# Reordering of the per-batch software pipeline on all compute engines, with the first half of the V split moved from GpSimd to VectorE

A Trainium2 kernel in raw Bass, reviewed for correctness before it was run.

## The reference

~~~python
import numpy as np
import jax
import jax.numpy as jnp
def _softmax(x, axis=-1):
    return jax.nn.softmax(x, axis=axis)
def _gelu(x):
    return jax.nn.gelu(x, approximate=True)
def _silu(x):
    return jax.nn.silu(x)
def _sigmoid(x):
    return jax.nn.sigmoid(x)
def _layernorm(x, axis=-1, eps=1e-05):
    m = jnp.mean(x, axis=axis, keepdims=True)
    v = jnp.var(x, axis=axis, keepdims=True)
    return (x - m) / jnp.sqrt(v + eps)
def _scatter_add(tgt, idx, src, axis=0):
    return tgt.at[idx].add(src)
def _segment_sum(src, seg, n):
    return jax.ops.segment_sum(src, seg, n)
kernel_name = 'mk_xattn_ffn_d1_seqx_r4_cc21e9'
def setup_inputs(seed: int=0):
    np.random.seed(seed)
    _w = jnp.asarray
    def _rec_inputs():
        import jax
        import jax.numpy as jnp
        _rk = jax.random.key(seed)
        x = 7.22e-05 + 1 * jax.random.normal(jax.random.fold_in(_rk, 1), (32, 128, 1024), jnp.float32)
        _lenS = 128 - jax.random.randint(jax.random.fold_in(_rk, 7), (32,), 0, max(1, 128 // 4) + 1, jnp.int32)
        _lenS2 = 128 - jax.random.randint(jax.random.fold_in(_rk, 8), (32,), 0, max(1, 128 // 4) + 1, jnp.int32)
        _ctx_4096P = jax.random.normal(jax.random.fold_in(_rk, 11), (32, 16, 1024), jnp.float32)
        _ctx_4096c = jax.random.dirichlet(jax.random.fold_in(_rk, 511), 0.3 * jnp.ones((16,), jnp.float32), (32, 128))
        _ctx_4096t = jnp.einsum('bsk,bkd->bsd', _ctx_4096c, _ctx_4096P)
        _ctx_4096t = _ctx_4096t * jax.lax.rsqrt(jnp.mean(jnp.square(_ctx_4096t)) + 1e-12) * 0.953939
        ctx_4096 = 4.13588e-05 + 0.999923 * (_ctx_4096t + 0.3 * jax.random.normal(jax.random.fold_in(_rk, 611), (32, 128, 1024), jnp.float32))
        return (x, ctx_4096)
    x, ctx_4096 = _rec_inputs()
    def _L0_xattn_setup():
        import jax, jax.numpy as jnp
        import numpy as np
        HEADS = 8
        WINDOW = 16
        def _pointwise(W, b, t):
            return jnp.einsum('oc,bct->bot', W, t) + b[None, :, None]
        key = jax.random.key(seed)
        ks = jax.random.split(key, 10)
        B, C, T = (4, 128, 1024)
        s = 0.02
        return {'x': jax.random.normal(ks[0], (B, C, T), jnp.float32), 'cond': jax.random.normal(ks[1], (B, C, T), jnp.float32), 'Wq': jax.random.normal(ks[2], (C, C), jnp.float32) * s, 'bq': jnp.zeros((C,), jnp.float32), 'Wk': jax.random.normal(ks[3], (C, C), jnp.float32) * s, 'bk': jnp.zeros((C,), jnp.float32), 'Wv': jax.random.normal(ks[4], (C, C), jnp.float32) * s, 'bv': jnp.zeros((C,), jnp.float32), 'Wo': jax.random.normal(ks[5], (C, C), jnp.float32) * s, 'bo': jnp.zeros((C,), jnp.float32)}
    _L0_xattn_all = _L0_xattn_setup()
    _L0_xattn_in = {k: v for k, v in _L0_xattn_all.items() if k in ('Wq', 'bq', 'Wk', 'bk', 'Wv', 'bv', 'Wo', 'bo')}
    del _L0_xattn_all
    def _L0_ffn_setup():
        import jax, jax.numpy as jnp
        import numpy as np
        N_EXPERTS = 8
        TOP_K = 2
        D_MODEL = 1024
        RANK = 64
        key = jax.random.key(seed)
        k0, k1, k2, k3 = jax.random.split(key, 4)
        inputs = jax.random.normal(k0, (4, 512, D_MODEL), dtype=jnp.float32)
        gate_w = jax.random.normal(k1, (N_EXPERTS, D_MODEL), dtype=jnp.float32) * 0.02
        lora_A = jax.random.normal(k2, (N_EXPERTS, RANK, D_MODEL), dtype=jnp.float32) * 0.02
        lora_B = jax.random.normal(k3, (N_EXPERTS, D_MODEL, RANK), dtype=jnp.float32) * 0.02
        return {'inputs': inputs, 'gate_w': gate_w, 'lora_A': lora_A, 'lora_B': lora_B}
    _L0_ffn_all = _L0_ffn_setup()
    _L0_ffn_in = {k: v for k, v in _L0_ffn_all.items() if k in ('gate_w', 'lora_A', 'lora_B')}
    del _L0_ffn_all
    return {'x': x, 'ctx_4096': ctx_4096, 'L0_xattn_Wq': _L0_xattn_in['Wq'], 'L0_xattn_bq': _L0_xattn_in['bq'], 'L0_xattn_Wk': _L0_xattn_in['Wk'], 'L0_xattn_bk': _L0_xattn_in['bk'], 'L0_xattn_Wv': _L0_xattn_in['Wv'], 'L0_xattn_bv': _L0_xattn_in['bv'], 'L0_xattn_Wo': _L0_xattn_in['Wo'], 'L0_xattn_bo': _L0_xattn_in['bo'], 'L0_ffn_gate_w': _L0_ffn_in['gate_w'], 'L0_ffn_lora_A': _L0_ffn_in['lora_A'], 'L0_ffn_lora_B': _L0_ffn_in['lora_B']}
def reference(x, ctx_4096, L0_xattn_Wq, L0_xattn_bq, L0_xattn_Wk, L0_xattn_bk, L0_xattn_Wv, L0_xattn_bv, L0_xattn_Wo, L0_xattn_bo, L0_ffn_gate_w, L0_ffn_lora_A, L0_ffn_lora_B):
    import jax
    import jax.numpy as jnp
    def _L0_xattn_ref(x, cond, Wq, bq, Wk, bk, Wv, bv, Wo, bo):
        import jax, jax.numpy as jnp
        import numpy as np
        HEADS = 8
        WINDOW = 16
        def _pointwise(W, b, t):
            return jnp.einsum('oc,bct->bot', W, t) + b[None, :, None]
        B, C, T = x.shape
        H, W = (HEADS, WINDOW)
        hd = C // H
        scale = hd ** (-0.5)
        pad_left = W // 2
        pad_right = W - pad_left - 1
        q = _pointwise(Wq, bq, x)
        k = _pointwise(Wk, bk, cond)
        v = _pointwise(Wv, bv, cond)
        k = jnp.pad(k, ((0, 0), (0, 0), (pad_left, pad_right)))
        v = jnp.pad(v, ((0, 0), (0, 0), (pad_left, pad_right)))
        idx = jnp.arange(T)[:, None] + jnp.arange(W)[None, :]
        k_win = k[:, :, idx].reshape(B, H, hd, T, W)
        v_win = v[:, :, idx].reshape(B, H, hd, T, W)
        qh = q.reshape(B, H, hd, T)
        dots = jnp.einsum('bhdt,bhdtw->bhtw', qh, k_win) * scale
        attn = jax.nn.softmax(dots, axis=-1)
        out = jnp.einsum('bhtw,bhdtw->bhdt', attn, v_win)
        out = out.reshape(B, C, T)
        return _pointwise(Wo, bo, out)
    def _L0_ffn_ref(inputs, gate_w, lora_A, lora_B):
        import jax, jax.numpy as jnp
        import numpy as np
        N_EXPERTS = 8
        TOP_K = 2
        D_MODEL = 1024
        RANK = 64
        x = inputs.reshape(-1, inputs.shape[-1])
        T = x.shape[0]
        gate_probs = jax.nn.softmax(x @ gate_w.T, axis=-1)
        weights, sel = jax.lax.top_k(gate_probs, TOP_K)
        weights = weights / jnp.sum(weights, axis=-1, keepdims=True)
        w_full = jnp.zeros((T, N_EXPERTS), dtype=x.dtype).at[jnp.arange(T)[:, None], sel].add(weights)
        out = jnp.zeros((T, D_MODEL), dtype=x.dtype)
        for e in range(N_EXPERTS):
            y = x @ lora_A[e].T @ lora_B[e].T
            out = out + w_full[:, e:e + 1] * y
        return out.reshape(inputs.shape[:-1] + (D_MODEL,))
    x = x + _L0_xattn_ref(_layernorm(x, axis=-1), ctx_4096, L0_xattn_Wq, L0_xattn_bq, L0_xattn_Wk, L0_xattn_bk, L0_xattn_Wv, L0_xattn_bv, L0_xattn_Wo, L0_xattn_bo)
    x = x + _L0_ffn_ref(_layernorm(x, axis=-1), L0_ffn_gate_w, L0_ffn_lora_A, L0_ffn_lora_B)
    return x
_drawn_inputs = setup_inputs
def setup_inputs(seed=0):
    import zlib
    import numpy as np
    out = dict(_drawn_inputs(seed))
    spreads = {'L0_xattn_bq': (0.0, 0.8),
     'L0_xattn_bk': (0.0, 0.8),
     'L0_xattn_bv': (0.0, 0.356),
     'L0_xattn_bo': (0.0, 0.1)}
    factors = {'ctx_4096': 4.123, 'L0_xattn_Wq': 8.0, 'L0_xattn_Wk': 8.0, 'L0_xattn_Wv': 4.117}
    for name, (base, spread) in spreads.items():
        noise = np.random.default_rng([zlib.crc32(name.encode()), seed]).standard_normal(out[name].shape)
        drawn = base * np.exp(spread * noise) if base else spread * noise
        out[name] = jnp.asarray(drawn.astype(out[name].dtype))
    for name, factor in factors.items():
        out[name] = (out[name] * factor).astype(out[name].dtype)
    return out
~~~

## The kernel before

This version passed the check below.

Parts that the change does not touch are left out, as marked.

~~~python
from contextlib import ExitStack
import numpy as np
import concourse.bass as bass
from concourse import mybir
F32 = mybir.dt.float32
F32R = mybir.dt.float32r
BF16 = mybir.dt.bfloat16
U32 = mybir.dt.uint32
ALU = mybir.AluOpType
ACT = mybir.ActivationFunctionType
AX_X = mybir.AxisListType.X
P = 128
T = 1024
BATCHES = 32
HEADS = 8
HD = P // HEADS
WINDOW = 16
PAD_LEFT = WINDOW // 2
QT = 16
KT = 32
TILES = T // QT
CHUNKS = 4
CT = TILES // CHUNKS
CW = CT * KT
HT = TILES // 2
GROUPS = 4
KPAD = T + 2 * PAD_LEFT
PAIRS = 4
PW = P // PAIRS
EXPERTS = 8
RANK = 64
ER = EXPERTS * RANK
FK = T // P
EK = ER // P
HALF = T // 2
ER2 = ER // 2
DW = ER + EXPERTS
D1 = ER2 + EXPERTS
EPS = 1e-5
SCALE = HD ** -0.5
MASKED = -1e30
# ... lines 42 to 55 left out
def build(nc, x, ctx, wqkvo, biases, down_w, up_w, ident_in, masks_in, consts_in, out):
    with ExitStack() as stack:
        def sb(name, shape, dt=F32):
            return stack.enter_context(nc.sbuf_tensor(name, shape, dt))
        def psum(name, cols):
            return stack.enter_context(nc.psum_tensor(name, [P, cols], F32))
        def sem(name):
            return stack.enter_context(nc.semaphore(name))
# ... lines 64 to 163 left out
        def _(sp):
            def load_piece(n):
                source, buffer, _ = pieces[n]
                sp.dma_start(buffer, source).then_inc(weights_in[n], 16)
            def place_q(half):
                w = QT * HT
                for h in range(HEADS):
                    rows = slice(HD * h, HD * (h + 1))
                    sp.dma_start(q_diag[rows, :, h * w:(h + 1) * w],
                                 q_parts[rows, :, half * w:(half + 1) * w]).then_inc(q_placed, 16)
            def place_v():
                w = PW * HT
                for g in range(PAIRS):
                    rows = slice(PW * g, PW * (g + 1))
                    sp.dma_start(v_diag[rows, :, g * w:(g + 1) * w],
                                 v_parts[rows, :, :]).then_inc(v_placed, 16)
            def constants():
                load_piece(0)
# ... lines 182 to 185 left out
            def step(later, ahead, cur, prev, old):
                later_row, ahead_row, prev_row, old_row = (b and b.row(sp) for b in (later, ahead, prev, old))
                if prev:
                    if prev.c >= 2:
                        sp.wait_ge(stored[prev.parity], prev.turn(0))
                    if prev.c <= 1:
                        sp.wait_ge(weights_lo, 5)
                    sp.dma_start(resid[prev.parity], x[prev_row]).then_inc(resid_in[prev.parity], 16)
                if cur:
                    sp.wait_ge(scores_done, cur.count(CHUNKS, 2))
                    place_q(1)
                if ahead:
                    sp.wait_ge(xn_lo, ahead.count(1, 1))
                    sp.dma_start(raw[:], ctx[ahead_row]).then_inc(raw_in, 16)
                    if ahead.c == 0:
                        load_piece(1)
# ... lines 202 to 204 left out
                if cur:
                    if cur.c >= 1:
                        sp.wait_ge(pv_done, cur.count(CHUNKS, 0))
                    else:
                        sp.wait_ge(v_diag_zero, 1)
                    sp.wait_ge(v_part3, cur.count(CHUNKS, 2))
                    place_v()
                if later:
                    if later.c >= 1:
                        sp.wait_ge(ctx_lo, later.count(1, 0))
                    sp.dma_start(raw[:], x[later_row]).then_inc(raw_in, 16)
                    if later.c == 0:
                        constants()
# ... lines 218 to 224 left out
                if cur:
                    sp.wait_ge(pv_done, cur.count(CHUNKS, 2))
                    sp.wait_ge(v_part3, cur.count(CHUNKS, 4))
                    place_v()
                if old:
                    sp.wait_ge(result_done, old.count(2, 2))
                    sp.dma_start(out[old_row], resid[old.parity]).then_inc(stored[old.parity], 16)
            steps(sp, step)
# ... lines 233 to 235 left out
        def _(pe):
            pe.wait_ge(weights_lo, 1)
            pe.wait_ge(masks_ready, 2)
            pe.wait_ge(pads_zero, 4)
# ... lines 240 to 280 left out
            def transposes(bank, source, blocks):
# ... lines 282 to 284 left out
                return last
            def down(n, f):
                lo, hi = ((0, D1), (D1, DW))[n]
                last = product(bank_a[:, n * HALF:n * HALF + hi - lo], mid_split,
                               slice(f * P, (f + 1) * P), down_split,
                               slice(f * DW + lo, f * DW + hi), f == 0, f == FK - 1)
                if f == FK - 1:
                    last.then_inc(down_done, 1)
            def up(n, e):
                last = product(bank_a[:, n * HALF:(n + 1) * HALF], ht_split,
                               slice(e * P, (e + 1) * P), up_split,
                               slice(e * T + n * HALF, e * T + (n + 1) * HALF),
                               e == 0, e == EK - 1)
                if e == EK - 1:
                    last.then_inc(up_done, 1)
            def step(later, ahead, cur, prev, old):
                if cur:
                    if old:
                        pe.wait_ge(x1_done, old.count(2, 2))
                    else:
                        pe.wait_ge(k_out, cur.count(1, 1))
                    for n in range(6):
                        last = project_pass(n, bank_c, 2, src_split)
                    last.then_inc(v_done, 1)
                    pe.wait_ge(k_part3, cur.count(1, 1))
                    pe.wait_ge(q_placed, cur.count(32 * HEADS, 16 * HEADS))
                for m in range(2):
                    if m == 1 and old:
                        pe.wait_ge(xn2_done, old.count(1, 1))
                        if old.c >= 1:
                            pe.wait_ge(result_done, old.count(2, 0))
                        transposes(bank_a, q_xn2, range(0, 4)).then_inc(xt_done, 1)
                        transposes(bank_a, q_xn2, range(4, FK)).then_inc(xt_done, 1)
                    if cur:
                        open_scores(cur, m)
                        for s in range(GROUPS):
                            scores_group(m, s)
                if prev:
                    pe.wait_ge(v_placed, prev.count(32 * PAIRS, 32 * PAIRS))
                if old:
                    pe.wait_ge(xt_hi, old.count(2, 2))
                    pe.wait_ge(xt_lo, old.count(2, 2))
                    if old.c == 0:
                        pe.wait_ge(weights_lo, 5)
                for m in range(2, CHUNKS):
                    if prev:
                        pe.wait_ge(prob_part3, prev.count(CHUNKS, m + 1))
                        pe.wait_ge(attn_done, prev.count(CHUNKS, m - 1))
                    for s in range(GROUPS):
                        if prev:
                            weighted_group(m, s)
                        if old:
                            down(0, (m - 2) * GROUPS + s)
                        if m == 2 and ahead:
                            if s == 0:
                                pe.wait_ge(xn_hi, ahead.count(1, 1))
                                pe.wait_ge(xn_lo, ahead.count(1, 1))
                                if cur:
                                    pe.wait_ge(v_out, cur.count(1, 1))
                            for n in ((0, 1), (2,), (3, 4), (5,))[s]:
                                last = project_pass(n, bank_c, 0, src_split)
                            if s == GROUPS - 1:
                                last.then_inc(q_done, 1)
                if cur:
                    pe.wait_ge(q_placed, cur.count(32 * HEADS, 32 * HEADS))
                for m in range(2, CHUNKS):
                    if cur:
                        open_scores(cur, m)
                    for s in range(GROUPS):
                        if cur:
                            scores_group(m, s)
                        if m == 2 and old:
                            down(1, 2 * s)
                            down(1, 2 * s + 1)
                        if m == 3 and ahead:
                            if s == 0:
                                pe.wait_ge(ctx_hi, ahead.count(1, 1))
                                pe.wait_ge(ctx_lo, ahead.count(1, 1))
                                pe.wait_ge(q_out, ahead.count(1, 1))
                            for n in ((0, 1), (2,), (3, 4), (5,))[s]:
                                last = project_pass(n, bank_c, 1, src_split)
                            if s == GROUPS - 1:
                                last.then_inc(k_done, 1)
                        if m == 3 and s == 2 and old:
                            pe.wait_ge(h_done, old.count(2, 2))
                            transposes(bank_a, h_sb, range(EK)).then_inc(ht_done, 1)
                if cur:
                    pe.wait_ge(v_placed, cur.count(32 * PAIRS, 16 * PAIRS))
                for m in range(2):
                    if cur:
                        pe.wait_ge(prob_part3, cur.count(CHUNKS, m + 1))
                        if cur.c >= 1:
                            pe.wait_ge(attn_done, cur.count(CHUNKS, m - 1))
                    for s in range(GROUPS):
                        if cur:
                            weighted_group(m, s)
                        if m == 0 and s >= 1 and prev:
                            if s == 1:
                                pe.wait_ge(attn_hi, prev.count(1, 1))
                                pe.wait_ge(attn_lo, prev.count(1, 1))
                                if ahead:
                                    pe.wait_ge(k_out, ahead.count(1, 1))
                                elif cur:
                                    pe.wait_ge(v_out, cur.count(1, 1))
                            for n in (2 * s - 2, 2 * s - 1):
                                last = project_pass(n, bank_c, 3, mid_split)
                                if n % 3 == 2:
                                    last.then_inc(o_done, 1)
                        if old:
                            if m == s == 0:
                                pe.wait_ge(ht_hi, old.count(1, 1))
                                pe.wait_ge(ht_lo, old.count(1, 1))
                            up(m, s)
            steps(pe, step)
        @block.scalar
        def _(act):
            def split_hi(n):
                _, exact, parts = pieces[n]
                act.wait_ge(weights_in[n], 16)
                nc.scalar.activation(parts[:, 0, :], exact, ACT.Copy).then_inc(weights_hi, 1)
            split_hi(0)
            act.wait_ge(small_in, 16 * 4)
# ... lines 407 to 409 left out
            def even_heads(b, m):
                act.wait_ge(pv_done, b.count(CHUNKS, m + 1))
                if m == 0 and b.c >= 1:
                    act.wait_ge(attn_lo, b.count(1, 0))
                src = bank_b[2 + m % 2][:].rearrange("p (n h i) -> p n h i", h=2, i=QT)
# ... lines 415 to 417 left out
            def exponentials(cur, m):
                act.wait_ge(shifted, cur.count(CHUNKS, m + 1))
                half = slice(m % 2 * CW, (m % 2 + 1) * CW)
                nc.scalar.activation(prob[:, half], prob[:, half], ACT.Exp).then_inc(exp_done, 1)
            def weights_part1(b, m):
                at = m % 2 * CW
                act.wait_ge(prob_t_done, b.count(CHUNKS, m + 1))
                if b.c >= 1:
                    act.wait_ge(pv_done, b.count(CHUNKS, m - 3))
                elif m == 0:
                    act.wait_ge(weights_lo, 5)
                nc.scalar.activation(prob_parts[:, 0, m * CW:(m + 1) * CW], prob_t[:, at:at + CW],
                                     ACT.Copy).then_inc(prob_part1, 1)
            def weights_part2(b, m):
                at = m % 2 * CW
                act.wait_ge(prob_rest, b.count(CHUNKS, m + 1))
                nc.scalar.activation(prob_parts[:, 1, m * CW:(m + 1) * CW], prob_t[:, at:at + CW],
                                     ACT.Copy).then_inc(prob_part2, 1)
            def v_first(cur, half):
                act.wait_ge(v_t_done, cur.count(2, half + 1))
                if half or cur.c >= 1:
                    act.wait_ge(v_placed, cur.count(32 * PAIRS, 16 * PAIRS * half))
                nc.scalar.activation(v_parts[:, 0, :], v_t[:], ACT.Copy).then_inc(v_part1, 1)
            def v_second(cur, half):
                act.wait_ge(v_rest, cur.count(2, half + 1))
                nc.scalar.activation(v_parts[:, 1, :], v_t[:], ACT.Copy).then_inc(v_part2, 1)
            def step(later, ahead, cur, prev, old):
                if old:
                    for n in range(2):
                        act.wait_ge(xt_done, old.count(2, n + 1))
                        if n == 0:
                            act.wait_ge(o_done, old.count(2, 2))
                        half = slice(n * HALF, (n + 1) * HALF)
                        nc.scalar.activation(mid_split[:, 0, half], bank_a[:, half],
                                             ACT.Copy).then_inc(xt_hi, 1)
                if prev:
                    weights_part2(prev, 3)
                if cur:
                    act.wait_ge(v_done, cur.count(1, 1))
                    act.wait_ge(k_part3, cur.count(1, 1))
                    nc.scalar.activation(kv_sb[:, PAD_LEFT:PAD_LEFT + T], bank_c[:], ACT.Identity,
                                         bias=bias[:, 2:3]).then_inc(v_out, 1)
                    if cur.c == 0:
                        split_hi(1)
                        split_hi(2)
                        split_hi(3)
                        split_hi(4)
                    exponentials(cur, 0)
                    exponentials(cur, 1)
                    weights_part1(cur, 0)
                if ahead:
                    act.wait_ge(q_done, ahead.count(1, 1))
                    if old:
                        act.wait_ge(xt_done, old.count(2, 2))
                    elif ahead.c >= 1:
                        act.wait_ge(q_part3, ahead.count(1, 0))
                    if ahead.c == 0:
                        act.wait_ge(bq_ready, 1)
                    nc.scalar.activation(q_xn2[:].rearrange("p (h i n) -> p h n i", h=2, n=HT),
                                         bank_c[:].rearrange("p (h n i) -> p h n i", h=2, i=QT),
                                         ACT.Identity, bias=bq_scaled[:], scale=SCALE).then_inc(q_out, 1)
                    act.wait_ge(q_out, ahead.count(1, 1))
                    if ahead.c >= 1:
                        act.wait_ge(q_placed, ahead.count(32 * HEADS, 0))
                    nc.scalar.activation(q_parts[:, 0, :], q_xn2[:], ACT.Copy).then_inc(q_part1, 1)
                if cur:
                    v_first(cur, 0)
                    weights_part2(cur, 0)
                if prev:
                    even_heads(prev, 2)
                if cur:
                    weights_part1(cur, 1)
                    v_second(cur, 0)
                if prev:
                    even_heads(prev, 3)
                if old:
                    act.wait_ge(gate_step, old.count(13, 7))
                    nc.scalar.activation(gate[:, 1:2], gate[:, 0:1], ACT.Exp).then_inc(gap_exp, 1)
                if cur:
                    weights_part2(cur, 1)
                if ahead:
                    act.wait_ge(q_rest, ahead.count(1, 1))
                    nc.scalar.activation(q_parts[:, 1, :], q_xn2[:], ACT.Copy).then_inc(q_part2, 1)
                if cur:
                    exponentials(cur, 2)
                if old:
                    act.wait_ge(ht_done, old.count(1, 1))
                    if old.c >= 1:
                        act.wait_ge(up_done, old.count(2, 0))
                    nc.scalar.activation(ht_split[:, 0, :], bank_a[:, 0:ER], ACT.Copy).then_inc(ht_hi, 1)
                if ahead:
                    act.wait_ge(k_done, ahead.count(1, 1))
                    if cur:
                        act.wait_ge(v_t_done, cur.count(2, 2))
                    nc.scalar.activation(kv_sb[:, PAD_LEFT:PAD_LEFT + T], bank_c[:], ACT.Identity,
                                         bias=bias[:, 1:2]).then_inc(k_out, 1)
                    act.wait_ge(k_out, ahead.count(1, 1))
                    if ahead.c >= 1:
                        act.wait_ge(scores_done, ahead.count(CHUNKS, 0))
                    nc.scalar.activation(k_parts[:, 0, PAD_LEFT:PAD_LEFT + T], kv_sb[:, PAD_LEFT:PAD_LEFT + T],
                                         ACT.Copy).then_inc(k_part1, 1)
                if cur:
                    exponentials(cur, 3)
                if ahead:
                    act.wait_ge(k_rest, ahead.count(1, 1))
                    nc.scalar.activation(k_parts[:, 1, PAD_LEFT:PAD_LEFT + T], kv_sb[:, PAD_LEFT:PAD_LEFT + T],
                                         ACT.Copy).then_inc(k_part2, 1)
                if cur:
                    weights_part1(cur, 2)
                    v_first(cur, 1)
                    even_heads(cur, 0)
                if prev:
                    act.wait_ge(ln2_step, prev.count(6, 6))
                    if ahead:
                        act.wait_ge(q_part3, ahead.count(1, 1))
                    elif old:
                        act.wait_ge(xt_done, old.count(2, 2))
                    nc.scalar.activation(q_xn2[:], resid[prev.parity], ACT.Identity, bias=shift[:, 1:2],
                                         scale=rstd[:, 1:2]).then_inc(xn2_done, 1)
                if later:
                    act.wait_ge(ln1_step, later.count(6, 6))
                    nc.scalar.activation(raw[:], raw[:], ACT.Identity, bias=shift[:, 0:1],
                                         scale=rstd[:, 0:1]).then_inc(xn_done, 1)
                if cur:
                    weights_part2(cur, 2)
                    v_second(cur, 1)
                    weights_part1(cur, 3)
                    even_heads(cur, 1)
            steps(act, step)
        @block.vector
        def _(dve):
            def split_lo(n):
                _, exact, parts = pieces[n]
                dve.wait_ge(weights_hi, n + 1)
                nc.vector.tensor_tensor(parts[:, 1, :], exact, parts[:, 0, :].bitcast(F32),
                                        ALU.subtract).then_inc(weights_lo, 1)
            split_lo(0)
            dve.wait_ge(small_in, 16 * 4)
# ... lines 556 to 568 left out
            def layernorm_shift(which, semaphore, batch):
                nc.vector.scalar_tensor_tensor(shift[:, which:which + 1], moments[:, which, 0:1], -1.0,
                                               rstd[:, which:which + 1], ALU.mult,
                                               ALU.mult).then_inc(semaphore, 1)
            def join_heads(prev, m):
                dve.wait_ge(even_out, prev.count(CHUNKS, m + 1))
                src = bank_b[2 + m % 2][:].rearrange("p (n h i) -> p n h i", h=2, i=QT)
# ... lines 576 to 578 left out
            def choose_experts(old):
                dve.wait_ge(down_done, old.count(2, 1))
                nc.vector.tensor_copy(logits[:], bank_a[:, ER2:D1]).then_inc(gate_step, 1)
                dve.wait_ge(gate_step, old.count(13, 1))
                fence(gate_step, 2)
# ... lines 584 to 589 left out
                nc.vector.tensor_tensor(gate[:, 0:1], top[:, 1:2], top[:, 0:1],
                                        ALU.subtract).then_inc(gate_step, 1)
                dve.wait_ge(gap_exp, old.count(1, 1))
                nc.vector.tensor_scalar(gate[:, 2:3], gate[:, 1:2], 1.0, None, ALU.add).then_inc(gate_step, 1)
# ... lines 594 to 616 left out
            def scores_shift(cur, m):
# ... lines 618 to 624 left out
                nc.vector.tensor_tensor(prob[:, m % 2 * CW:(m % 2 + 1) * CW].rearrange("p (n j) -> p n j", j=KT), scores,
                                        row_max[:, cols].unsqueeze(2).broadcast_to([P, CT, KT]),
                                        ALU.subtract).then_inc(shifted, 1)
            def weights_sum(cur, m):
                cols = slice(m * CT, (m + 1) * CT)
                dve.wait_ge(exp_done, cur.count(CHUNKS, m + 1))
# ... lines 631 to 633 left out
                dve.wait_ge(sum_done, cur.count(CHUNKS, m + 1))
                if m == 0 and cur.c >= 1:
                    dve.wait_ge(prob_done, cur.count(CHUNKS, 0))
                nc.vector.reciprocal(row_inv[:, cols], row_sum[:, cols]).then_inc(inv_done, 1)
            def weights_transpose(cur, m):
                at = m % 2 * CW
                dve.wait_ge(prob_done, cur.count(CHUNKS, m + 1))
                if m >= 2 or cur.c >= 1:
                    dve.wait_ge(prob_part3, cur.count(CHUNKS, m - 1))
                nc.vector.transpose(prob_t[:, at:at + CW], prob[:, at:at + CW]).then_inc(prob_t_done, 1)
            def weights_rest(b, m):
                tile = prob_t[:, m % 2 * CW:(m % 2 + 1) * CW]
                dve.wait_ge(prob_part1, b.count(CHUNKS, m + 1))
                nc.vector.tensor_tensor(tile, tile, prob_parts[:, 0, m * CW:(m + 1) * CW],
                                        ALU.subtract).then_inc(prob_rest, 1)
            def weights_part3(b, m):
                cols = slice(m * CW, (m + 1) * CW)
                dve.wait_ge(prob_part2, b.count(CHUNKS, m + 1))
                nc.vector.tensor_tensor(prob_parts[:, 2, cols], prob_t[:, m % 2 * CW:(m % 2 + 1) * CW],
                                        prob_parts[:, 1, cols], ALU.subtract).then_inc(prob_part3, 1)
            def v_transpose(cur, half):
                dve.wait_ge(v_out, cur.count(1, 1))
                if half or cur.c >= 1:
                    dve.wait_ge(v_part3, cur.count(CHUNKS, 2 * half))
                windows = bass.AP(tensor=kv_sb[:].tensor, offset=half * HT * QT,
                                  ap=[[KPAD, P], [QT, HT], [1, KT]])
                nc.vector.transpose(v_t[:].rearrange("p (c n) -> p n c", n=HT),
                                    windows).then_inc(v_t_done, 1)
            def add_mixture(old, n):
                y = resid[old.parity][:, n * HALF:(n + 1) * HALF]
                dve.wait_ge(up_done, old.count(2, n + 1))
                nc.vector.tensor_tensor(y, bank_a[:, n * HALF:(n + 1) * HALF], y,
                                        ALU.add).then_inc(result_done, 1)
            def step(later, ahead, cur, prev, old):
                if ahead:
                    dve.wait_ge(xn_done, ahead.count(1, 1))
                    if cur:
                        dve.wait_ge(v_done, cur.count(1, 1))
                    nc.vector.tensor_copy(src_split[:, 0, :], raw[:]).then_inc(xn_hi, 1)
                if prev:
                    weights_rest(prev, 3)
                if old:
                    for n in range(2):
                        half = slice(n * HALF, (n + 1) * HALF)
                        dve.wait_ge(xt_hi, old.count(2, n + 1))
                        nc.vector.tensor_tensor(mid_split[:, 1, half], bank_a[:, half],
                                                mid_split[:, 0, half].bitcast(F32),
                                                ALU.subtract).then_inc(xt_lo, 1)
                if prev:
                    weights_part3(prev, 3)
                if cur:
                    scores_shift(cur, 0)
                    if cur.c == 0:
                        for n in range(1, len(pieces)):
                            split_lo(n)
                    weights_sum(cur, 0)
                    scores_shift(cur, 1)
                    weights_transpose(cur, 0)
                    weights_sum(cur, 1)
                    v_transpose(cur, 0)
                    weights_rest(cur, 0)
                if prev:
                    join_heads(prev, 2)
                if cur:
                    weights_transpose(cur, 1)
                    weights_part3(cur, 0)
                if ahead:
                    dve.wait_ge(raw_in, ahead.count(32, 32))
                    dve.wait_ge(q_done, ahead.count(1, 1))
                    nc.vector.tensor_copy(src_split[:, 0, :], raw[:]).then_inc(ctx_hi, 1)
                if cur:
                    weights_rest(cur, 1)
                if prev:
                    join_heads(prev, 3)
                if old:
                    choose_experts(old)
                    weigh_experts(old, 0)
                if cur:
                    weights_part3(cur, 1)
                if old:
                    weigh_experts(old, 1)
# ... lines 715 to 719 left out
                if cur:
                    scores_shift(cur, 2)
                    v_transpose(cur, 1)
                    weights_sum(cur, 2)
                if old:
                    dve.wait_ge(ht_hi, old.count(1, 1))
                    nc.vector.tensor_tensor(ht_split[:, 1, :], bank_a[:, 0:ER],
                                            ht_split[:, 0, :].bitcast(F32),
                                            ALU.subtract).then_inc(ht_lo, 1)
                if cur:
                    scores_shift(cur, 3)
                    weights_transpose(cur, 2)
                if prev:
                    x1 = resid[prev.parity]
                    dve.wait_ge(resid_in[prev.parity], prev.turn(1))
                    for n in range(2):
                        half = slice(n * HALF, (n + 1) * HALF)
                        dve.wait_ge(o_done, prev.count(2, n + 1))
                        nc.vector.scalar_tensor_tensor(x1[:, half], bank_c[:, half], bias[:, 3:4],
                                                       x1[:, half], ALU.add,
                                                       ALU.add).then_inc(x1_done, 1)
                    dve.wait_ge(x1_done, prev.count(2, 2))
                    layernorm_stats(1, x1, ln2_step, prev)
                if cur:
                    weights_rest(cur, 2)
                    weights_sum(cur, 3)
                if later:
                    dve.wait_ge(raw_in, later.count(32, 16))
                    layernorm_stats(0, raw, ln1_step, later)
                if prev:
                    dve.wait_ge(rstd2, prev.count(1, 1))
                    layernorm_shift(1, ln2_step, prev)
                if cur:
                    join_heads(cur, 0)
                if later:
                    dve.wait_ge(rstd1, later.count(1, 1))
                    layernorm_shift(0, ln1_step, later)
                if old:
                    add_mixture(old, 0)
                if cur:
                    weights_part3(cur, 2)
                    weights_transpose(cur, 3)
                    join_heads(cur, 1)
                if old:
                    add_mixture(old, 1)
            steps(dve, step)
        @block.gpsimd
        def _(pool):
            for padded in (k_parts[:], kv_sb[:].unsqueeze(1)):
                nc.gpsimd.memset(padded[:, :, 0:PAD_LEFT], 0.0).then_inc(pads_zero, 1)
                nc.gpsimd.memset(padded[:, :, PAD_LEFT + T:KPAD], 0.0).then_inc(pads_zero, 1)
            nc.gpsimd.memset(q_diag[:], 0.0).then_inc(q_diag_zero, 1)
            pool.wait_ge(small_in, 16 * 4)
            def weights_norm(cur, m):
                cols = slice(m * CT, (m + 1) * CT)
                pool.wait_ge(inv_done, cur.count(CHUNKS, m + 1))
                p3 = prob[:, m % 2 * CW:(m % 2 + 1) * CW].rearrange("p (n j) -> p n j", j=KT)
                nc.gpsimd.tensor_tensor(p3, p3, row_inv[:, cols].unsqueeze(2).broadcast_to([P, CT, KT]),
                                        ALU.mult).then_inc(prob_done, 1)
            def v_leave(cur, half):
                pool.wait_ge(v_part1, cur.count(2, half + 1))
                nc.gpsimd.tensor_tensor(v_t[:], v_t[:], v_parts[:, 0, :], ALU.subtract).then_inc(v_rest, 1)
            def v_third(cur, half):
                pool.wait_ge(v_part2, cur.count(2, half + 1))
                nc.gpsimd.tensor_tensor(v_parts[:, 2, :], v_t[:], v_parts[:, 1, :],
                                        ALU.subtract).then_inc(v_part3, 2)
            def step(later, ahead, cur, prev, old):
                if ahead:
                    pool.wait_ge(xn_hi, ahead.count(1, 1))
                    nc.gpsimd.tensor_tensor(src_split[:, 1, :], raw[:], src_split[:, 0, :].bitcast(F32),
                                            ALU.subtract).then_inc(xn_lo, 1)
                if cur:
                    if cur.c == 0:
                        pool.wait_ge(weights_lo, 4)
                        nc.gpsimd.memset(v_diag_f32, 0.0).then_inc(v_diag_zero, 1)
                    weights_norm(cur, 0)
                    weights_norm(cur, 1)
                if ahead:
                    pool.wait_ge(q_part1, ahead.count(1, 1))
                    nc.gpsimd.tensor_tensor(q_xn2[:], q_xn2[:], q_parts[:, 0, :],
                                            ALU.subtract).then_inc(q_rest, 1)
                if cur:
                    v_leave(cur, 0)
                if ahead:
                    pool.wait_ge(ctx_hi, ahead.count(1, 1))
                    nc.gpsimd.tensor_tensor(src_split[:, 1, :], raw[:], src_split[:, 0, :].bitcast(F32),
                                            ALU.subtract).then_inc(ctx_lo, 1)
                if cur:
                    v_third(cur, 0)
                if ahead:
                    pool.wait_ge(q_part2, ahead.count(1, 1))
                    nc.gpsimd.tensor_tensor(q_parts[:, 2, :], q_xn2[:], q_parts[:, 1, :],
                                            ALU.subtract).then_inc(q_part3, 1)
                if prev:
                    pool.wait_ge(attn_hi, prev.count(1, 1))
                    nc.gpsimd.tensor_tensor(mid_split[:, 1, :], attn[:], mid_split[:, 0, :].bitcast(F32),
                                            ALU.subtract).then_inc(attn_lo, 1)
                if cur:
                    weights_norm(cur, 2)
                if ahead:
                    pool.wait_ge(k_part1, ahead.count(1, 1))
                    nc.gpsimd.tensor_tensor(kv_sb[:, PAD_LEFT:PAD_LEFT + T], kv_sb[:, PAD_LEFT:PAD_LEFT + T],
                                            k_parts[:, 0, PAD_LEFT:PAD_LEFT + T],
                                            ALU.subtract).then_inc(k_rest, 1)
                if ahead:
                    k_part = k_parts[:, :, PAD_LEFT:PAD_LEFT + T]
                    pool.wait_ge(k_part2, ahead.count(1, 1))
                    nc.gpsimd.tensor_tensor(k_part[:, 2, :], kv_sb[:, PAD_LEFT:PAD_LEFT + T], k_part[:, 1, :],
                                            ALU.subtract).then_inc(k_part3, 1)
                if prev:
                    pool.wait_ge(ln2_step, prev.count(6, 5))
                    nc.gpsimd.tensor_tensor(rstd[:, 1:2], var_eps[:, 1:2], consts[:, 2:3],
                                            ALU.pow).then_inc(rstd2, 1)
                if later:
                    pool.wait_ge(ln1_step, later.count(6, 5))
                    nc.gpsimd.tensor_tensor(rstd[:, 0:1], var_eps[:, 0:1], consts[:, 2:3],
                                            ALU.pow).then_inc(rstd1, 1)
                if cur:
# ... lines 838 to 854 left out
def kernel(**inputs):
# ... lines 856 to 874 left out
    args = [nc.dram_tensor(k, v.shape, mybir.dt.from_np(v.dtype), kind="ExternalInput").ap()
            for k, v in arrays.items()]
    out = nc.dram_tensor("out", x.shape, mybir.dt.float32, kind="ExternalOutput").ap()
# ... lines 878 to 881 left out
~~~

## The change

The change reschedules one pipeline step so that each engine has less idle time. TensorE issues the FFN transposes, down projection and up projection later among the attention matmuls. ScalarE and VectorE finish the V split and the attention-weight split of a chunk sooner. The two subtractions that split the first half of V into three parts move from GpSimd to VectorE, which lets GpSimd compute the low part of the context earlier. The arithmetic and the semaphore counts per batch are meant to stay as they were.

~~~diff
--- before.py
+++ after.py
@@ -308,34 +308,28 @@
                     last.then_inc(v_done, 1)
                     pe.wait_ge(k_part3, cur.count(1, 1))
                     pe.wait_ge(q_placed, cur.count(32 * HEADS, 16 * HEADS))
                 for m in range(2):
-                    if m == 1 and old:
-                        pe.wait_ge(xn2_done, old.count(1, 1))
-                        if old.c >= 1:
-                            pe.wait_ge(result_done, old.count(2, 0))
-                        transposes(bank_a, q_xn2, range(0, 4)).then_inc(xt_done, 1)
-                        transposes(bank_a, q_xn2, range(4, FK)).then_inc(xt_done, 1)
                     if cur:
                         open_scores(cur, m)
-                        for s in range(GROUPS):
+                    for s in range(GROUPS):
+                        if cur:
                             scores_group(m, s)
+                        if m == 1 and s == 1 and old:
+                            pe.wait_ge(xn2_done, old.count(1, 1))
+                            if old.c >= 1:
+                                pe.wait_ge(result_done, old.count(2, 0))
+                            transposes(bank_a, q_xn2, range(0, 4)).then_inc(xt_done, 1)
+                            transposes(bank_a, q_xn2, range(4, FK)).then_inc(xt_done, 1)
                 if prev:
                     pe.wait_ge(v_placed, prev.count(32 * PAIRS, 32 * PAIRS))
-                if old:
-                    pe.wait_ge(xt_hi, old.count(2, 2))
-                    pe.wait_ge(xt_lo, old.count(2, 2))
-                    if old.c == 0:
-                        pe.wait_ge(weights_lo, 5)
                 for m in range(2, CHUNKS):
                     if prev:
                         pe.wait_ge(prob_part3, prev.count(CHUNKS, m + 1))
                         pe.wait_ge(attn_done, prev.count(CHUNKS, m - 1))
                     for s in range(GROUPS):
                         if prev:
                             weighted_group(m, s)
-                        if old:
-                            down(0, (m - 2) * GROUPS + s)
                         if m == 2 and ahead:
                             if s == 0:
                                 pe.wait_ge(xn_hi, ahead.count(1, 1))
                                 pe.wait_ge(xn_lo, ahead.count(1, 1))
@@ -344,8 +338,15 @@
                             for n in ((0, 1), (2,), (3, 4), (5,))[s]:
                                 last = project_pass(n, bank_c, 0, src_split)
                             if s == GROUPS - 1:
                                 last.then_inc(q_done, 1)
+                        if old:
+                            if m == 2 and s == 0:
+                                pe.wait_ge(xt_hi, old.count(2, 2))
+                                pe.wait_ge(xt_lo, old.count(2, 2))
+                                if old.c == 0:
+                                    pe.wait_ge(weights_lo, 5)
+                            down(0, (m - 2) * GROUPS + s)
                 if cur:
                     pe.wait_ge(q_placed, cur.count(32 * HEADS, 32 * HEADS))
                 for m in range(2, CHUNKS):
                     if cur:
@@ -364,9 +365,9 @@
                             for n in ((0, 1), (2,), (3, 4), (5,))[s]:
                                 last = project_pass(n, bank_c, 1, src_split)
                             if s == GROUPS - 1:
                                 last.then_inc(k_done, 1)
-                        if m == 3 and s == 2 and old:
+                        if m == 3 and s == 3 and old:
                             pe.wait_ge(h_done, old.count(2, 2))
                             transposes(bank_a, h_sb, range(EK)).then_inc(ht_done, 1)
                 if cur:
                     pe.wait_ge(v_placed, cur.count(32 * PAIRS, 16 * PAIRS))
@@ -390,12 +391,14 @@
                                 last = project_pass(n, bank_c, 3, mid_split)
                                 if n % 3 == 2:
                                     last.then_inc(o_done, 1)
                         if old:
-                            if m == s == 0:
+                            g = m * GROUPS + s
+                            if g == 1:
                                 pe.wait_ge(ht_hi, old.count(1, 1))
                                 pe.wait_ge(ht_lo, old.count(1, 1))
-                            up(m, s)
+                            for n in ((), (0,), (1,), (2,), (3,), (4,), (5,), (6, 7))[g]:
+                                up(*divmod(n, EK))
             steps(pe, step)
         @block.scalar
         def _(act):
             def split_hi(n):
@@ -464,8 +467,9 @@
                         split_hi(4)
                     exponentials(cur, 0)
                     exponentials(cur, 1)
                     weights_part1(cur, 0)
+                    v_first(cur, 0)
                 if ahead:
                     act.wait_ge(q_done, ahead.count(1, 1))
                     if old:
                         act.wait_ge(xt_done, old.count(2, 2))
@@ -475,20 +479,20 @@
                         act.wait_ge(bq_ready, 1)
                     nc.scalar.activation(q_xn2[:].rearrange("p (h i n) -> p h n i", h=2, n=HT),
                                          bank_c[:].rearrange("p (h n i) -> p h n i", h=2, i=QT),
                                          ACT.Identity, bias=bq_scaled[:], scale=SCALE).then_inc(q_out, 1)
+                if cur:
+                    weights_part2(cur, 0)
+                    v_second(cur, 0)
+                if ahead:
                     act.wait_ge(q_out, ahead.count(1, 1))
                     if ahead.c >= 1:
                         act.wait_ge(q_placed, ahead.count(32 * HEADS, 0))
                     nc.scalar.activation(q_parts[:, 0, :], q_xn2[:], ACT.Copy).then_inc(q_part1, 1)
-                if cur:
-                    v_first(cur, 0)
-                    weights_part2(cur, 0)
                 if prev:
                     even_heads(prev, 2)
                 if cur:
                     weights_part1(cur, 1)
-                    v_second(cur, 0)
                 if prev:
                     even_heads(prev, 3)
                 if old:
                     act.wait_ge(gate_step, old.count(13, 7))
@@ -517,14 +521,15 @@
                     nc.scalar.activation(k_parts[:, 0, PAD_LEFT:PAD_LEFT + T], kv_sb[:, PAD_LEFT:PAD_LEFT + T],
                                          ACT.Copy).then_inc(k_part1, 1)
                 if cur:
                     exponentials(cur, 3)
+                    weights_part1(cur, 2)
                 if ahead:
                     act.wait_ge(k_rest, ahead.count(1, 1))
                     nc.scalar.activation(k_parts[:, 1, PAD_LEFT:PAD_LEFT + T], kv_sb[:, PAD_LEFT:PAD_LEFT + T],
                                          ACT.Copy).then_inc(k_part2, 1)
                 if cur:
-                    weights_part1(cur, 2)
+                    weights_part2(cur, 2)
                     v_first(cur, 1)
                     even_heads(cur, 0)
                 if prev:
                     act.wait_ge(ln2_step, prev.count(6, 6))
@@ -538,9 +543,8 @@
                     act.wait_ge(ln1_step, later.count(6, 6))
                     nc.scalar.activation(raw[:], raw[:], ACT.Identity, bias=shift[:, 0:1],
                                          scale=rstd[:, 0:1]).then_inc(xn_done, 1)
                 if cur:
-                    weights_part2(cur, 2)
                     v_second(cur, 1)
                     weights_part1(cur, 3)
                     even_heads(cur, 1)
             steps(act, step)
@@ -658,8 +662,15 @@
                 windows = bass.AP(tensor=kv_sb[:].tensor, offset=half * HT * QT,
                                   ap=[[KPAD, P], [QT, HT], [1, KT]])
                 nc.vector.transpose(v_t[:].rearrange("p (c n) -> p n c", n=HT),
                                     windows).then_inc(v_t_done, 1)
+            def v_leave(cur, half):
+                dve.wait_ge(v_part1, cur.count(2, half + 1))
+                nc.vector.tensor_tensor(v_t[:], v_t[:], v_parts[:, 0, :], ALU.subtract).then_inc(v_rest, 1)
+            def v_third(cur, half):
+                dve.wait_ge(v_part2, cur.count(2, half + 1))
+                nc.vector.tensor_tensor(v_parts[:, 2, :], v_t[:], v_parts[:, 1, :],
+                                        ALU.subtract).then_inc(v_part3, 2)
             def add_mixture(old, n):
                 y = resid[old.parity][:, n * HALF:(n + 1) * HALF]
                 dve.wait_ge(up_done, old.count(2, n + 1))
                 nc.vector.tensor_tensor(y, bank_a[:, n * HALF:(n + 1) * HALF], y,
@@ -686,22 +697,24 @@
                     if cur.c == 0:
                         for n in range(1, len(pieces)):
                             split_lo(n)
                     weights_sum(cur, 0)
+                    v_transpose(cur, 0)
                     scores_shift(cur, 1)
                     weights_transpose(cur, 0)
                     weights_sum(cur, 1)
-                    v_transpose(cur, 0)
                     weights_rest(cur, 0)
-                if prev:
-                    join_heads(prev, 2)
-                if cur:
-                    weights_transpose(cur, 1)
-                    weights_part3(cur, 0)
+                    v_leave(cur, 0)
                 if ahead:
                     dve.wait_ge(raw_in, ahead.count(32, 32))
                     dve.wait_ge(q_done, ahead.count(1, 1))
                     nc.vector.tensor_copy(src_split[:, 0, :], raw[:]).then_inc(ctx_hi, 1)
+                if cur:
+                    weights_transpose(cur, 1)
+                    weights_part3(cur, 0)
+                    v_third(cur, 0)
+                if prev:
+                    join_heads(prev, 2)
                 if cur:
                     weights_rest(cur, 1)
                 if prev:
                     join_heads(prev, 3)
@@ -728,8 +741,10 @@
                                             ALU.subtract).then_inc(ht_lo, 1)
                 if cur:
                     scores_shift(cur, 3)
                     weights_transpose(cur, 2)
+                    weights_sum(cur, 3)
+                    weights_rest(cur, 2)
                 if prev:
                     x1 = resid[prev.parity]
                     dve.wait_ge(resid_in[prev.parity], prev.turn(1))
                     for n in range(2):
@@ -740,10 +755,9 @@
                                                        ALU.add).then_inc(x1_done, 1)
                     dve.wait_ge(x1_done, prev.count(2, 2))
                     layernorm_stats(1, x1, ln2_step, prev)
                 if cur:
-                    weights_rest(cur, 2)
-                    weights_sum(cur, 3)
+                    weights_part3(cur, 2)
                 if later:
                     dve.wait_ge(raw_in, later.count(32, 16))
                     layernorm_stats(0, raw, ln1_step, later)
                 if prev:
@@ -753,16 +767,15 @@
                     join_heads(cur, 0)
                 if later:
                     dve.wait_ge(rstd1, later.count(1, 1))
                     layernorm_shift(0, ln1_step, later)
+                if cur:
+                    weights_transpose(cur, 3)
                 if old:
                     add_mixture(old, 0)
-                if cur:
-                    weights_part3(cur, 2)
-                    weights_transpose(cur, 3)
+                    add_mixture(old, 1)
+                if cur:
                     join_heads(cur, 1)
-                if old:
-                    add_mixture(old, 1)
             steps(dve, step)
         @block.gpsimd
         def _(pool):
             for padded in (k_parts[:], kv_sb[:].unsqueeze(1)):
@@ -794,19 +807,15 @@
                         nc.gpsimd.memset(v_diag_f32, 0.0).then_inc(v_diag_zero, 1)
                     weights_norm(cur, 0)
                     weights_norm(cur, 1)
                 if ahead:
+                    pool.wait_ge(ctx_hi, ahead.count(1, 1))
+                    nc.gpsimd.tensor_tensor(src_split[:, 1, :], raw[:], src_split[:, 0, :].bitcast(F32),
+                                            ALU.subtract).then_inc(ctx_lo, 1)
+                if ahead:
                     pool.wait_ge(q_part1, ahead.count(1, 1))
                     nc.gpsimd.tensor_tensor(q_xn2[:], q_xn2[:], q_parts[:, 0, :],
                                             ALU.subtract).then_inc(q_rest, 1)
-                if cur:
-                    v_leave(cur, 0)
-                if ahead:
-                    pool.wait_ge(ctx_hi, ahead.count(1, 1))
-                    nc.gpsimd.tensor_tensor(src_split[:, 1, :], raw[:], src_split[:, 0, :].bitcast(F32),
-                                            ALU.subtract).then_inc(ctx_lo, 1)
-                if cur:
-                    v_third(cur, 0)
                 if ahead:
                     pool.wait_ge(q_part2, ahead.count(1, 1))
                     nc.gpsimd.tensor_tensor(q_parts[:, 2, :], q_xn2[:], q_parts[:, 1, :],
                                             ALU.subtract).then_inc(q_part3, 1)
~~~

## The check

The check is the build for the chip, then a run in the instruction-level simulator with its race detector on. The run must end, and the outputs must be finite and agree with the reference within bounds. The ways it can end:

A. it passes
B. a data race: two accesses to the same memory (SBUF, PSUM or DRAM) that nothing orders, a PSUM bank conflict among them
C. a semaphore race: a wait that different increments can meet, or an increment or clear that is not ordered with a wait and can change what the wait sees
D. deadlock or hang: instructions wait on each other for ever, whether the build finds the cycle, the simulator stops, or the run times out
E. NaN or inf turns up in an output or on the way
F. wrong values: finite, but they differ from the reference by more than the check allows
G. a read of memory that was never written or still holds another tile's data, or an access out of bounds
H. the build refuses the kernel: no space, an operand or instruction that the hardware rules do not allow, or a check of the builder such as low-precision accumulation
I. the chip stops the program with an error

## The review, before the run

The order of risk is: the shared semaphores of the V split, a wait cycle from the reordering, reuse of `bank_a`, then in-order counts.

**V split over two engines.** VectorE now runs `v_leave(cur, 0)` and `v_third(cur, 0)`. GpSimd keeps its own helpers, and half 1 must be in its omitted tail, because nothing else could have run it before. So `v_rest` (+1) and `v_part3` (+2) each have two incrementing engines.
- `v_rest`: VectorE raises it to 2c+1, and ScalarE's `v_second(cur, 0)` waits for that. GpSimd's increment needs `v_part1` = 2c+2, from `v_first(cur, 1)`, which is later on ScalarE. The next VectorE increment needs `v_part1` = 2c+3, after `v_second(cur, 1)` has met 2c+2.
- `v_part3`: VectorE raises it to 4c+2, awaited by SP and by `v_transpose(cur, 1)`. GpSimd's move to 4c+4 hangs on `v_first(cur, 1)`, which waits for both `v_t_done` and `v_placed`, so both waits come first. The next 4c+6 follows `v_placed` = 128(c+1), which SP issues after waiting for 4c+4. No wait can be met by the wrong increment.
- `v_t`: each in-place step is ordered by `v_t_done`, `v_part1`, `v_rest`, `v_part2`, `v_part3`. That covers VectorE's read of its own transpose, because `v_part1` follows ScalarE's wait on `v_t_done`.
- `v_parts`: `v_first` waits for the earlier placement DMAs. VectorE's write of part 2 inherits that through `v_part2`.
- Dtypes match the existing `weights_rest` and `weights_part3` forms.

**Deadlock, full step.**
- VectorE reaches `v_leave(cur, 0)` needing only the first two score chunks, `v_out`, `prob_done` 1 and ScalarE work placed before the `q_done` wait. That ScalarE work now includes `v_first(cur, 0)`.
- `q_done` needs `xt_hi`/`xt_lo`, both early. Then `ctx_hi` runs, and ScalarE gives `prob_part2` 1 and `v_part2` without needing anything later on VectorE.
- `weights_rest(cur, 2)` now precedes the residual add. It needs `weights_part1(cur, 2)`, which follows `k_done`, `ht_done` and `exponentials(cur, 3)`. Those need `ctx_lo`, `h_done` and `shifted` 4, all earlier.
- `weights_part3(cur, 2)` needs `weights_part2(cur, 2)`, now ahead of `even_heads(cur, 0)`.
- `weights_transpose(cur, 3)` needs GpSimd's last norm. That follows `ln1_step` 5 and `ln2_step` 5, both issued earlier on VectorE.
- SP's V placement needs `v_part3` = 4c+2. The context load it issues beforehand is the one `ctx_hi` waits for.
- In the edge steps the moved waits stay under their own `old`, `cur` or `ahead` guards.

**`bank_a`.**
- Transposes still wait for `xn2_done` and the previous `result_done`.
- `down(0, 0)` still follows `xt_hi` and `xt_lo` = 2. The wait moved past weighted and Q matmuls, which use other banks.
- The h transposes still wait for `h_done` = 2.
- `up` starts at g = 1, behind `ht_hi` and `ht_lo`. The table lists 0 to 7 once each, and `divmod(n, 4)` gives halves 0 and 1 with e from 0 to 3, so start, stop and two `up_done` per batch hold.
- VectorE reads half 0 while TensorE writes half 1, which is a different bank.

**`bank_c`, `src_split`, `raw`.** The V, Q, K, O sequence is still gated by `v_out`, `q_out`, `k_out` and `x1_done`. `ctx_hi` waits for `q_done` and `raw_in`, and `ctx_lo` waits for `ctx_hi`.

**Counts.** `prob_part1`, `prob_part2`, `prob_part3`, `prob_rest`, `prob_t_done`, `inv_done`, `even_out` and `attn_done` are still raised in chunk order 0 to 3. `prob_t` reuse keeps its `prob_part3` waits.

**Numerics.** The products and subtractions are the same, so no new error appears.

**Least trusted place.** At c = 0, `v_transpose(cur, 0)` now runs before VectorE has waited for `prob_done`, and that wait implied `weights_lo` of at least 4. This matters only if `v_t` overlays a weight staging buffer. The visible guards on first use (`v_diag_f32`, `prob_parts`, `resid`) suggest it does not. `v_first` still follows the `weights_lo` 5 wait.

A 88%, B 4%, C 3%, D 3%, E 0.5%, F 0.5%, G 0.5%, H 0.5%, I 0%.

Forecast: A.

## The result

The version passed the check.

## Which parts matter

Each of these was run through the same check:

- the change without its part at lines 312 to 348 (from `if m == 1 and old:`) of the kernel before: passed the check
- the change without its part at lines 744 to 808 (from `weights_rest(cur, 2)`) of the kernel before: failed with a data race ("RaceCondition: Single-core race (core 0) / WRITE(v_t) without proper synchronization with prior op READ(v_t) which is DVE instruction #36, but this WRITE is only synchronized with DVE instructions through #32. / Prior Instruction I-8646 : DVE TensorTensor out=[dt.bfloat16@v_parts_set+2048:[[3072, 128], [1, 1024]]] in=[dt.float32@v_t_set:[[1024, 128], [1, 1024]], dt.bfloat16@v_parts_set+1024:[[3072, 128], [1, 1024]]] op=AluOpType.subtract  update:S[v_part3]+=2")

## Why

**V split on two engines.** VectorE now runs `v_leave(cur, 0)` and `v_third(cur, 0)`. The same two calls are deleted from GpSimd's printed step, whose helpers remain, so half 1 must be called in the omitted tail.

Each access to `v_t` in half 0 is ordered by a wait:
- `act.wait_ge(v_t_done, cur.count(2, half + 1))` puts `v_first` behind the transpose.
- `dve.wait_ge(v_part1, cur.count(2, half + 1))` puts the in-place subtraction behind ScalarE's read.
- `act.wait_ge(v_rest, cur.count(2, half + 1))` and `dve.wait_ge(v_part2, cur.count(2, half + 1))` order the last two steps.
- `dve.wait_ge(v_part3, cur.count(CHUNKS, 2 * half))` holds back the next overwrite of `v_t`.

`v_part3` rises by 2 on VectorE and by 2 on GpSimd, which is 4 per batch. GpSimd's half needs `v_first(cur, 1)`, and that follows `v_t_done` of the second transpose. That transpose had already waited for 4c+2, so the two increments cannot change places.

**What the left-out run shows.** Lines 744 to 808 include GpSimd's deletions. Without that part, half 0 runs on both engines. The race names a VectorE read of `v_t` that raises `v_part3`, and on VectorE only `v_third(cur, 0)` does that.

After `v_leave(cur, 0)`, VectorE's new order issues the context copy, `weights_transpose(cur, 1)`, `weights_part3(cur, 0)` and `v_third(cur, 0)`. The last is four instructions later, which fits #32 and #36.

The writer is then most likely GpSimd's leftover `v_leave(cur, 0)`. It stands behind `q_part1`. ScalarE raises `q_part1` after `v_second(cur, 0)`, which had waited for VectorE's `v_rest`, so GpSimd is ordered up to `v_leave` and no further. The message does not print the writer, so this is an inference.

That variant also repeats `weights_rest(cur, 2)` and `weights_sum(cur, 3)`. It therefore does not isolate VectorE's tail edits.

**Earlier transpose of V.** `v_transpose(cur, 0)` now follows `weights_sum(cur, 0)`, which waits for `exp_done`. ScalarE issues that exponential after `v_out`, so the wait for `v_out` cannot close a new cycle. The other wait, for the previous batch's `v_part3`, rests on GpSimd's omitted tail of the step before.

**ScalarE before `q_done`.** `v_first(cur, 0)` needs only that transpose and the previous placements. VectorE reaches the transpose without needing `q_done`. In the kernel before, the transpose also stood ahead of the `ctx_hi` copy, where VectorE waits for `q_done`.

**TensorE and `bank_a`.** The waits for `xn2_done` and `result_done` moved together with the transposes, and the `xt_hi` and `xt_lo` waits still stand before `down(0, 0)`. Leaving this part out also passed, so both placements pass this check.

The table for `up` lists 0 to 7 once. With `EK` = 4, `divmod(n, EK)` gives each half four products and one `up_done`. The `ht_hi` and `ht_lo` waits come at g = 1, where the first product is issued. A product listed at g = 0 would have read `ht_split` unordered (not run).

**Not settled.** The body of `open_scores`, GpSimd's tail and the memory overlays are not printed. The pass covers them, but no printed line explains them.

## On a chip

The pass does not show that the schedule is faster on a chip. The Trainium skill's SBUF page says that a VectorE instruction with two SBUF inputs contends with a GpSimd instruction that reads SBUF, and the moved subtractions have two SBUF inputs; this concerns time, and no chip run is shown.

## The review in hindsight

The forecast was right. The deciding step was the V split paragraph: it took `v_rest` and `v_part3` as semaphores raised by two engines, worked out 2c+1, 4c+2 and 4c+4, and showed that GpSimd's increments hang on `v_first(cur, 1)`. It also inferred correctly that half 1 had to be in the omitted tail.

Two gaps are real. The proof rests on GpSimd no longer issuing half 0, yet the review did not name the deletion of those two calls as the line everything depends on. The left-out run most likely races there, while the review gave least trust to a possible overlay of `v_t`.

The deadlock section also starts at `v_leave`. It does not mention that the transposes raising `xt_done` now stand behind `open_scores(cur, 1)` and two score groups, although ScalarE's step opens by waiting for `xt_done`. The body of `open_scores` is not printed, so this could only have been marked as open.

## What to carry to other kernels

When work moves from one engine to another, check that the old engine's calls are gone as well as that the new ones are ordered. In the run above, leaving out the part with the deletion gave a race on the in-place buffer. Where two engines then raise one semaphore, show that no wait can be met by the wrong increment, for instance because each later increment depends on something that happens after the earlier wait is met. A part whose removal also passes was not needed for the pass; the check says nothing of what it does to time on a chip.
